# A change to a kernel

A Trainium2 kernel in raw Bass. Each change is traced through the code before it is run; then its result is given, and at the end why.

## The inputs

From the reference program:

~~~python
kernel_name = 'mk_conv_attn_hybrid_d2_conv_nhwc128_a3e8ec'
~~~

The reference program's inputs, by name, type and shape:

~~~text
x: float32 [8, 56, 56, 128]
L0_conv_w_in: float32 [128, 128]
L0_conv_b_in: float32 [128]
L0_conv_dw_w: float32 [128, 1, 3, 3]
L0_conv_dw_b: float32 [128]
L0_conv_bn_g: float32 [128]
L0_conv_bn_b: float32 [128]
L0_conv_bn_m: float32 [128]
L0_conv_bn_v: float32 [128]
L0_conv_w_off: float32 [128, 72]
L0_conv_b_off: float32 [72]
L0_conv_w_msk: float32 [128, 36]
L0_conv_b_msk: float32 [36]
L0_conv_w_out: float32 [128, 128]
L0_conv_b_out: float32 [128]
L0_conv_ln1_g: float32 [128]
L0_conv_ln1_b: float32 [128]
L0_conv_w_fc1: float32 [128, 512]
L0_conv_b_fc1: float32 [512]
L0_conv_w_fc2: float32 [512, 128]
L0_conv_b_fc2: float32 [128]
L0_conv_ln2_g: float32 [128]
L0_conv_ln2_b: float32 [128]
L0_conv_gamma1: float32 [128]
L0_conv_gamma2: float32 [128]
L1_attn_Wq: float32 [128, 128]
L1_attn_Wk: float32 [128, 128]
L1_attn_Wv: float32 [128, 128]
L1_ffn_router_w: float32 [128, 8]
L1_ffn_router_b: float32 [8]
L1_ffn_expert_w: float32 [8, 128, 128]
L1_ffn_expert_b: float32 [8, 128]
~~~

## The kernel

This version passes the check below. Parts that the changes do not touch are left out, as marked.

~~~python
from contextlib import ExitStack
import concourse.bass as bass
from concourse import mybir
F32 = mybir.dt.float32
I32 = mybir.dt.int32
U32 = mybir.dt.uint32
ALU = mybir.AluOpType
ACT = mybir.ActivationFunctionType
AX = mybir.AxisListType
C = 128
IMG = 56
PAD = IMG + 2
TOK = IMG * IMG
ROWS = 8
CH = ROWS * IMG
NJ = IMG // ROWS
TT = 112
NT = CH // TT
G = 4
CG = C // G
P9 = 9
GP = G * P9
CORNERS = 4
POS = IMG + 1
BLK = 7
SLOTS2 = 7
CONV_AFTER = 2
PARTS = ((0, 4), (4, BLK))
TABLES = 3
LEAD = 8
FIRST = 1
PRIMED = 16
RING = 4
HID = 4 * C
NH = HID // C
NE = 8
NEG = -1.0e30
PT_BANKS = (6, 3)
FC1_BANKS = (6, 3)
K_BANK = 6
ROUTE_BANK = 3
# ... lines 42 to 48 stand in the diff
VALID = DY - 1
NB = (POS + 2 * VALID - 1) // (2 * VALID)
# ... lines 51 to 57 stand in the diff
        self.eng, self.sem, self.n = eng, sem, 0
    def did(self, ins):
        ins.then_inc(self.sem, 1)
        self.n += 1
        return ins
    def wait(self):
        self.eng.wait_ge(self.sem, self.n)
    def restart(self):
        self.wait()
        self.eng.sem_clear(self.sem)
        self.n = 0
def per_parity(j):
    return (NJ + 1) // 2 if j % 2 == 0 else NJ // 2
def build(nc, x, w, consts, out):
    N = x.shape[0]
    NTOK = N * TOK
    TILES = NTOK // 128
    SLOTS = TILES // BLK
    PAIR_TILES = 2 * TOK // 128
    PAIRS = N // 2
    CHUNKS = N * NJ
    assert N % 2 == 0 and PAIRS >= 3 and TILES % RING == 0 and TILES == PAIRS * SLOTS2 * BLK
    table = nc.dram_tensor("column_table", (TABLES * POS * G * PAD, 2 * CG), F32).ap()
# ... lines 81 to 83 left out
    row_d = nc.dram_tensor("dense_rows", (N * NJ, DENSE, ROWS_KEPT, CH), F32).ap()
    ctx = ExitStack()
    def sb(name, shape, dt=F32):
        return ctx.enter_context(nc.sbuf_tensor(name, shape, dt))
    def sem(name):
        return ctx.enter_context(nc.semaphore(name))
    with ctx:
        bank = [ctx.enter_context(nc.psum_tensor(f"bank{i}", [128, 512], F32)) for i in range(8)]
# ... lines 92 to 97 left out
        w_fc2 = sb("w_fc2", [C, NH, C])
        b_fc1 = sb("b_fc1", [C, NH])
# ... lines 100 to 110 left out
        ln_a = sb("ln_a", [128, 2, C])
        ln_c = sb("ln_c", [128, 2, C])
        b_rt = sb("b_rt", [TT, NE])
        b_om = sb("b_om", [TT, 3 * GP])
        grid = sb("grid", [TT, 2, NT, GP])
        gidx = sb("gidx", [TT, NT * GP])
        ioff = sb("ioff", [TT, N])
        causal = sb("causal", [TT, CH])
        lower = sb("lower", [TT, NE * NE])
        xin = sb("xin", [TT, 2, NT, C])
        xpad = sb("xpad", [C, PAD, PAD])
        xflat = sb("xflat", [C, 2, CH])
        proj = sb("proj", [TT, 2, NT, C])
        hT = sb("hT", [C, 2, CH])
        idx_s = sb("idx_s", [TT, NT * GP], U32)
        wts_s = sb("wts_s", [TT, NT * GP * CORNERS])
        dcol = sb("dcol", [128, NB + 2])
        w_out4 = sb("w_out4", [128, C])
        stripes = sb("stripes", [2 * PAD, NB, DY * CG])
        drow = sb("drow", [TT, DENSE, ROWS_KEPT, NT])
        dtmp = sb("dtmp", [TT, 4, DENSE, NT])
        dint = sb("dint", [TT, DENSE, NT], I32)
# ... lines 133 to 141 stand in the diff
        x0 = ring[0:TT].rearrange("p r e c -> p (r e c)")[:, 0:NJ * NT * C]\
            .rearrange("p (j t c) -> p j t c", j=NJ, c=C)
        proj0 = ring[0:TT].rearrange("p r e c -> p (r e c)")[:, NJ * NT * C:2 * NJ * NT * C]\
            .rearrange("p (j t c) -> p j t c", j=NJ, c=C)
        idx_r = sb("idx_r", [128, RING, GP], U32)
        wts_r = sb("wts_r", [128, RING, GP * CORNERS])
        y = sb("y", [128, 2, C])
        yT = sb("yT", [128, 128])
        z = sb("z", [128, BLK, C])
        x1 = sb("x1", [128, BLK, C])
        st = sb("st", [128, BLK, 6])
        mv = sb("mv", [128, BLK, 2])
        nwt = sb("nwt", [128, 6, BLK])
        seed = sb("seed", [128, BLK], I32)
        tin = sb("tin", [TT, 2, NT, C])
        xn = sb("xn", [TT, NT, C])
        xnT = sb("xnT", [C, CH])
        qT = sb("qT", [C, CH])
        kT = sb("kT", [C, NJ, CH])
        v = sb("v", [TT, NJ * NT, C])
        cmax = sb("cmax", [TT, NJ])
        nmax = sb("nmax", [TT, 1])
        rsum = sb("rsum", [TT, 2, NJ])
        rinv = sb("rinv", [TT, 2])
        pT = sb("pT", [TT, 2, NT, TT])
        t1 = sb("t1", [TT, NT, C])
        lg = sb("lg", [TT, NT, NE])
        cmp1, cmp2 = (pT[:, k].rearrange("p t k -> p (t k)")[:, 0:NT * NE * NE]
                      .rearrange("p (t a b) -> p t a b", t=NT, a=NE) for k in range(2))
        rank = sb("rank", [TT, NT * NE])
        gate = sb("gate", [TT, NT, NE])
        sred = sb("sred", [TT, 3, NT])
# ... lines 174 to 179 stand in the diff
            arena[0:TT, 2 * ng * k:2 * ng * (k + 1)].rearrange("p (a e) -> p a e", a=2) for k in range(5))
        rnd = arena[0:TT, 10 * ng:12 * ng].bitcast(I32).rearrange("p (a e) -> p a e", a=2)
        spot = arena[0:TT, 12 * ng:13 * ng]
# ... lines 183 to 191 stand in the diff
        cst_in = sem("cst_in")
        border_out = sem("border_out")
        x_in = [sem(f"x_in{i}") for i in range(2)]
        table_out = [sem(f"table_out{i}") for i in range(2)]
        iw_out = [sem(f"iw_out{i}") for i in range(2)]
        iw_in = sem("iw_in")
        passed = sem("passed")
        table_zeroed = sem("table_zeroed")
        x0_in = [sem(f"x0_in{j}") for j in range(NJ)]
        ident_in = sem("ident_in")
        w_in_in = sem("w_in_in")
        b_in_in = sem("b_in_in")
        cols_in = sem("cols_in")
        w_om_in = sem("w_om_in")
        b_om_in = sem("b_om_in")
        gathered = [sem(f"gathered{i}") for i in range(RING)]
        xb_in = [sem(f"xb_in{i}") for i in range(2)]
        tok_out = [sem(f"tok_out{i}") for i in range(2)]
        tok_in = [sem(f"tok_in{i}") for i in range(2)]
        o_out = sem("o_out")
        d_rows_out = sem("d_rows_out")
        d_rows_in = sem("d_rows_in")
# ... lines 214 to 280 left out
        dve_steps = sem("dve_steps")
# ... lines 282 to 284 left out
        table_v = table.rearrange("(n y g x) (b d) -> n y g x b d", n=TABLES, y=POS, g=G, x=PAD, b=2)
        table_r = table.rearrange("(n y g x) d -> n y g x d", n=TABLES, y=POS, g=G, x=PAD)
# ... lines 287 to 292 left out
        x_slot = x_tok.rearrange("(s k p) c -> s p k c", k=BLK, p=128)
        tok_slot = tok_d.rearrange("(s k p) c -> s p k c", k=BLK, p=128)
# ... lines 295 to 298 left out
        def zero_borders(eng, n, count):
# ... lines 300 to 302 left out
            for x_ in (0, PAD - 1):
# ... lines 304 to 316 left out
        def follows(k):
            return k % BLK not in (k0 for k0, _ in PARTS)
# ... lines 319 to 324 left out
        def keys(j, c, q):
            return (q + 1) * TT if c == j else CH
# ... lines 327 to 338 left out
        def timeline(eng, first_image, tile, attention, experts_front, mlp, dense):
            def attended(p, a):
                return 2 * p + a // NJ, a % NJ
            def slots(p):
                fixed = isinstance(p, int)
                for n in range(SLOTS2):
# ... lines 345 to 348 left out
                    for h, (k0, k1) in enumerate(PARTS):
                        att = not (fixed and p == 0 and n == 0 and h == 0)
                        i, j = attended(p, 2 * n - 1 + h)
                        now, then = (
# ... lines 353 to 362 left out
                        if att:
                            attention(i, j, h, s, (p, fronts[h]), first, second, extra, now)
                        else:
                            tile(*first)
                            dense(now)
                            tile(*second)
                            tile(*extra)
                        experts_front((i, j) if att else None, (p, fronts[h]) if live[h] else None, third,
                                      2 * s + h, g if att else 0, now)
                        if last:
                            tile(p, n, k1 - 1)
# ... lines 374 to 386 left out
        def _(sp):
# ... lines 388 to 421 left out
            def load_stripes(i):
# ... lines 423 to 425 left out
                sp.wait_ge(d_kept, FIRST + DENSE * i * NJ)
                sp.sem_inc(passed, 1)
                for b in range(2):
                    n = (STRIPES - b + 1) // 2
                    for pair in range(2):
                        y0 = VALID * b + 2 * pair
                        sp.dma_start(stripes[b * PAD:(b + 1) * PAD, 0:n, pair * 2 * CG:(pair + 1) * 2 * CG],
                                     table_r[i % TABLES, y0:y0 + 2 * VALID * (n - 1) + 1:2 * VALID, G - 1]
                                     .rearrange("k x d -> x k d")).then_inc(d_stripes_in, 16)
            def load_rows(i, j, gd, fronts):
                p, f = fronts_done(fronts)
                sp.wait_ge(d_kept, FIRST + DENSE * gd)
# ... lines 438 to 442 left out
                sp.wait_ge(d_rows_out, gd * 16 + 16)
                sp.sem_inc(passed, 1)
                for k in range(DENSE):
                    sp.dma_start(rows[k].rearrange("p a n -> p (a n)"),
                                 row_d[gd, k, 0:2].rearrange("a n -> (a n)").partition_broadcast(2 * PAD))\
                        .then_inc(d_rows_in, 16)
                    for dy in range(DY):
                        sp.dma_start(row_wts[k][dy * CG:(dy + 1) * CG], row_d[gd, k, 2 + dy].partition_broadcast(CG))\
                            .then_inc(d_rows_in, 16)
            def dense(now):
                load_rows(*dense_chunk(*now), (0, LEAD))
# ... lines 454 to 469 left out
            def load_residual(s, half):
                k0, k1 = PARTS[half]
                sp.dma_start(x1[:, k0:k1, :], x_slot[s, :, k0:k1]).then_inc(xb_in[half], 16)
# ... lines 473 to 503 left out
            def tile(p, n, k):
                t = n * BLK + k + RING
# ... lines 506 to 515 left out
            def attention(i, j, h, s, fronts, first, second, extra, now):
# ... lines 517 to 522 left out
            def mlp(s, n, half, last, fronts, n_att, then):
                k0, k1 = PARTS[half]
                if then:
                    i, j, gd = dense_chunk(*then)
                    if j == 0:
                        load_stripes(i)
                    load_rows(i, j, gd, fronts)
                sp.wait_ge(x2_made, FIRST + 2 * s + half + 1)
                sp.sem_inc(passed, 1)
                sp.dma_start(tok_slot[s, :, k0:k1], z[:, k0:k1, :]).then_inc(tok_out[half], 16)
# ... lines 533 to 540 left out
            def experts_front(unit, ahead, third, s, n_att, now):
# ... lines 542 to 553 left out
        def _(pool):
            def const(dst, src):
                pool.dma_start(dst, src).then_inc(cst_in, 16)
# ... lines 557 to 601 left out
            for n in range(TABLES):
                with pool.Fori(ends[n - 1] if n else 0, ends[n]) as q:
                    fill_ring(q, table[0:(n + 1) * POS * G * PAD])
# ... lines 605 to 607 left out
        def _(act):
# ... lines 609 to 618 left out
            def tile(p, n, k):
                if follows(k):
                    turned_tile(p * PAIR_TILES + n * BLK + k - 1)
# ... lines 622 to 624 left out
            def keep_weights(p, n, k):
                t = p * PAIR_TILES + n * BLK + k
# ... lines 627 to 635 left out
            def mlp(s, n, half, last, fronts, n_att, then):
                k0, k1 = PARTS[half]
                cols_ = (k1 - k0) * 128
                turned_tile(s * BLK + k1 - 1)
                act.wait_ge(x1_turned, FIRST + s * 2 + half + 1)
                act.activation(x1T[:, 0:cols_], bank[half][:, 0:cols_], ACT.Copy).then_inc(x1T_kept, 1)
                act.wait_ge(fc2_made, FIRST + s * 2 + half)
                for c in range(NH):
                    act.wait_ge(fc1_made, FIRST + s * (2 * NH) + half * NH + c + 1)
                    act.activation(hid[:, c, 0:cols_], bank[FC1_BANKS[c % 2]][:, 0:cols_], ACT.Gelu,
                                   bias=b_fc1[:, c:c + 1]).then_inc(hid_kept, 1)
            def hats(gd, stage):
                sample, pair = stage // (NB // 2), stage % (NB // 2)
                if pair == 0:
                    act.wait_ge(d_placed, FIRST + DENSE * gd + sample + 1)
                for k in (2 * pair, 2 * pair + 1):
                    if stage:
                        act.wait_ge(d_summed, FIRST + (DENSE * gd + sample) * NB + k - 1)
                    act.activation(hat[k % 2], place[sample], ACT.Abs, bias=dcol[0:2 * PAD, k:k + 1]).then_inc(d_distance, 1)
                act.wait_ge(d_distance, FIRST + DENSE * gd * NB + 2 * stage + 2)
                act.activation(hats2, hats2, ACT.Relu, bias=dcol[0:2 * PAD, NB:NB + 1], scale=-1.0)\
                    .then_inc(d_hat_made, 1)
            def dense(now):
                for stage in range(STAGES):
                    hats(dense_chunk(*now)[2], stage)
            def attention(i, j, h, s, fronts, first, second, extra, now):
                g = i * NJ + j
                gd = dense_chunk(*now)[2] if now else 0
                if now:
                    for stage in range(EARLY):
                        hats(gd, stage)
                act.wait_ge(xn_turned, FIRST + g + 1)
                act.activation(xnT[:, :], bank[XN_BANK][:, 0:CH], ACT.Copy).then_inc(xnT_kept, 1)
                act.wait_ge(qkv_made, FIRST + g * 3 + 1)
                act.activation(qT[:, :], bank[1][:, 0:CH], ACT.Copy, scale=float(C) ** -0.5).then_inc(qkv_kept, 1)
                act.wait_ge(qkv_made, FIRST + g * 3 + 2)
                if j == 0:
                    act.wait_ge(pv_made, FIRST + units(i, 0, 0))
                act.activation(kT[:, j], bank[K_BANK][:, 0:CH], ACT.Copy).then_inc(qkv_kept, 1)
                act.wait_ge(qkv_made, FIRST + g * 3 + 3)
                act.activation(v[:, NT * j:NT * (j + 1), :],
                               bank[3][0:TT, :].rearrange("p (t c) -> p t c", t=NT), ACT.Copy)\
                    .then_inc(qkv_kept, 1)
                if first:
                    tile(*first)
# ... lines 681 to 687 stand in the diff
                        act.wait_ge(t1_made, FIRST + qg - 1)
                    def exponentials(c):
                        n = keys(j, c, q)
                        act.activation(S[:, c, 0:n], S[:, c, 0:n], ACT.Exp, bias=nmax[:, 0:1],
                                       accum_out=rsum[:, q % 2, c:c + 1]).then_inc(p_made, 1)
                    for c in range(min(2, j + 1)):
                        exponentials(c)
                    for c in range(j + 1):
                        if c % 2 == 0:
                            act.wait_ge(p_turned, FIRST + u0 + c + 1)
                            act.wait_ge(pv_made, FIRST + u0 + max(c - 1, 0))
                            n = keys(j, c, q)
                            act.activation(pT[:, 0, 0:n // TT],
# ... lines 701 to 708 stand in the diff
                        tile(*extra)
            def keep_turned(i, c):
                act.wait_ge(f_turned, FIRST + i * NJ + c + 1)
                act.activation(xpad[:, 1 + ROWS * c:1 + ROWS * (c + 1), 1:1 + IMG],
                               bank[1][:, 0:CH].rearrange("c (h w) -> c h w", w=IMG), ACT.Copy)\
                    .then_inc(f_padded, 1)
                act.wait_ge(f_projected, FIRST + i * NJ + max(c - 1, 0))
                act.activation(xflat[:, c % 2].rearrange("c (t r w) -> c r t w", t=NT, w=IMG),
                               bank[1][:, 0:CH].rearrange("c (r t w) -> c r t w", t=NT, w=IMG), ACT.Copy)\
                    .then_inc(f_flat, 1)
            def first_image():
                for c in range(NJ):
                    keep_turned(0, c)
                    if c == CONV_AFTER:
                        hidden(0, 0)
                    if c == NJ - 2:
                        mask_exponentials(0, 0)
                act.wait_ge(consts_made, 3)
            def hidden(fi, fj):
                act.wait_ge(f_convolved, FIRST + fi * NJ + fj + 1)
                act.wait_ge(f_logits, FIRST + fi * NJ + max(fj - 1, 0))
                act.activation(hT[:, fj % 2], bank[1][:, 0:CH], ACT.Gelu,
# ... lines 731 to 734 left out
            def experts_front(unit, ahead, third, s, n_att, now):
                if ahead:
                    p, f = ahead
                    fi, fj = 2 * p + f // NJ, f % NJ
                    if not (isinstance(p, int) and p == 0 and f < LEAD):
                        act.wait_ge(d_kept, FIRST + DENSE * (p * (2 * NJ) + f - LEAD + 2))
# ... lines 741 to 745 left out
                if unit:
# ... lines 747 to 749 left out
                    act.activation(xnT[:, :], bank[0][:, 0:CH], ACT.Copy).then_inc(xmT_kept, 1)
# ... lines 751 to 754 left out
                if unit:
# ... lines 756 to 758 left out
                    for m in range(2 * NT):
                        t, half = m // 2, m % 2
                        if m == 2:
                            act.wait_ge(gate_turned, FIRST + g + 1)
                            act.activation(gT[:, :], bank[0][0:NE, 0:CH], ACT.Copy).then_inc(gT_kept, 1)
# ... lines 764 to 766 left out
                        for e in range(4):
                            ins = act.activation(
                                picked[:, t % 2, 4 * half + e], bank[EXPERT_BANKS[m % 3]][0:TT, e * C:(e + 1) * C],
                                ACT.Copy, scale=gate[:, t, 4 * half + e:4 * half + e + 1])
                        ins.then_inc(picked_made, 1)
            timeline(act, first_image, tile, attention, experts_front, mlp, dense)
        @block.vector
        def _(dve):
# ... lines 775 to 802 left out
            def layer_norm(src, dst, n, p, eps):
# ... lines 804 to 810 left out
                for k in range(n - 1):
                    step.did(dve.tensor_scalar(dst[:, k, :], src[:, k, :], mv[0:p, k, 0:1], r[:, k:k + 1],
                                               ALU.subtract, ALU.mult))
                return dve.tensor_scalar(dst[:, n - 1, :], src[:, n - 1, :], mv[0:p, n - 1, 0:1], r[:, n - 1:n],
                                         ALU.subtract, ALU.mult)
            for edge in (0, PAD - 1):
# ... lines 817 to 852 left out
            def keep_z(s, k):
                t = s * BLK + k
                for half, (k0, k1) in enumerate(PARTS):
                    if k == k0:
# ... lines 857 to 859 left out
            def multiply(p, n, k):
                t = p * PAIR_TILES + n * BLK + k
                r = t % RING
                dve.wait_ge(tile_ready, t + 2)
                dve.wait_ge(y_turned, FIRST + t - (1 if k % BLK else 0))
# ... lines 865 to 870 left out
            def sum_up(p, n, k):
                t = p * PAIR_TILES + n * BLK + k
                dve.wait_ge(weighted, FIRST + t + 1)
                dve.sem_inc(dve_passed, 1)
                step.restart()
                products = ring[:, bass.ds(t % RING, 1)].rearrange("p o e c -> p (o e) c")
                whole = (G - 1) * P9 * CORNERS
                step.did(dve.tensor_reduce(
                    y[:, k % BLK % 2, 0:(G - 1) * CG].rearrange("p (g c) -> p g c", g=G - 1),
                    products[:, 0:whole].rearrange("p (g e) c -> p g c e", g=G - 1), AX.X, ALU.add))
                dve.tensor_reduce(
                    y[:, k % BLK % 2, (G - 1) * CG:], products[:, whole:].rearrange("p e c -> p c e"), AX.X, ALU.add)\
                    .then_inc(y_made, 1)
                if follows(k):
                    keep_z(p * SLOTS2 + n, k - 1)
                step.wait()
                dve.wait_ge(y_made, FIRST + t + 1)
                dve.sem_inc(ring_free, 1)
            def tile(p, n, k):
                multiply(p, n, k)
                sum_up(p, n, k)
            def mlp(s, n, half, last, fronts, n_att, then):
# ... lines 893 to 899 stand in the diff
                        step.did(dve.bn_stats(st[:, k, :], z[:, k, :]))
                    step.wait()
                    for k in range(k0, k1):
                        step.did(dve.bn_aggr(mv[:, k, :], st[:, k, :]))
                    step.wait()
                    for k in range(k0, k1):
                        step.did(dve.scalar_tensor_tensor(z[:, k, :], z[:, k, :], mv[:, k, 0:1], ln_a[:, k_],
# ... lines 907 to 913 stand in the diff
                    return ins
                dve.wait_ge(xb_in[half], s * 16 + 16)
                step.did(shifted(0))
                keep_z(s, k1 - 1)
                dve.wait_ge(z_kept, FIRST + s * BLK + k1)
                normed_and_added(x1, 0).then_inc(x1_made, 1)
                dve.wait_ge(x1_made, FIRST + s * 2 + half + 1)
                step.did(shifted(1))
                dve.wait_ge(fc2_made, FIRST + s * 2 + half + 1)
                dve.tensor_tensor(z[:, k0:k1, :],
                                  bank[4 + half][:, 0:nk * C].rearrange("p (k c) -> p k c", c=C),
                                  b_fc2[:, :].unsqueeze(1).broadcast_to([128, nk, C]), ALU.add)\
                    .then_inc(m_kept, 1)
                dve.wait_ge(m_kept, FIRST + s * 2 + half + 1)
                normed_and_added(z, 1).then_inc(x2_made, 1)
                step.restart()
            def set_places(gd):
                dve.wait_ge(d_rows_in, (gd + 1) * (16 * DENSE * (1 + DY)))
                for k in range(DENSE):
                    step.did(dve.tensor_scalar(rows[k][:, 0], rows[k][:, 0], dcol[0:2 * PAD, NB + 1:NB + 2], 1.0,
                                               ALU.subtract, ALU.min))
                step.wait()
                for k in range(DENSE):
                    dve.scalar_tensor_tensor(place[k], rows[k][:, 0], -1.0, rows[k][:, 1], ALU.max, ALU.add)\
                        .then_inc(d_placed, 1)
            def keep_part(p, f, sample):
                gd = dense_chunk(p, f)[2]
                dve.wait_ge(d_summed, FIRST + (DENSE * gd + sample + 1) * NB)
                if sample == 0:
                    if not (isinstance(p, int) and p == 0 and f < 2):
                        dve.wait_ge(z_made, FIRST + p * PAIR_TILES + (f - 2) // 2 * BLK + (BLK if f % 2 else PARTS[0][1]))
                    dve.tensor_tensor(part[:, f % 2], bank[0][:, 0:CH], row_wts[0], ALU.mult).then_inc(d_kept, 1)
                else:
                    dve.wait_ge(d_kept, FIRST + DENSE * gd + sample)
                    step.did(dve.tensor_tensor(row_wts[sample], bank[0][:, 0:CH], row_wts[sample], ALU.mult))
                    step.wait()
                    dve.tensor_tensor(part[:, f % 2], part[:, f % 2], row_wts[sample], ALU.add).then_inc(d_kept, 1)
            def dense(now):
                set_places(dense_chunk(*now)[2])
                for k in range(DENSE):
                    keep_part(*now, k)
            def attention(i, j, h, s, fronts, first, second, extra, now):
# ... lines 956 to 959 left out
                if now:
                    set_places(dense_chunk(*now)[2])
# ... lines 962 to 967 left out
                def chunk_max(q, c):
                    u0 = units(i, j, q)
                    if c < j:
                        dve.wait_ge(s_made, FIRST + u0 + c + 1)
                        dve.wait_ge(p_turned, FIRST + (units(i, j, q - 1) + c + 1 if q else u0))
                        dve.tensor_scalar(S[:, c], bank[4 + c % 2][0:TT, 0:CH], 1.0, None, ALU.mult, ALU.max,
# ... lines 974 to 981 left out
                        dve.wait_ge(s_masked, FIRST + g * NT + q + 1)
                        step.did(dve.tensor_reduce(cmax[:, j:j + 1], S[:, j, 0:n], AX.X, ALU.max))
                def row_max(q):
                    step.wait()
                    dve.wait_ge(s_copied, FIRST + units_below(i, j, q) + j)
                    dve.wait_ge(p_made, FIRST + units(i, j, q))
                    dve.tensor_reduce(nmax[:, 0:1], cmax[:, 0:j + 1], AX.X, ALU.max, negate=True)\
                        .then_inc(max_made, 1)
                    dve.wait_ge(max_made, FIRST + g * NT + q + 1)
                for c in range(j + 1):
                    chunk_max(0, c)
                row_max(0)
                for q in range(NT):
                    u0 = units(i, j, q)
                    for c in range(j + 1):
                        if c % 2:
                            dve.wait_ge(p_turned, FIRST + u0 + c + 1)
                            dve.wait_ge(pv_made, FIRST + u0 + c - 1)
                            n = keys(j, c, q)
                            dve.tensor_copy(pT[:, 1, 0:n // TT],
                                            bank[3][0:TT, 0:n].rearrange("p (t k) -> p t k", k=TT))\
# ... lines 1003 to 1010 stand in the diff
                    step.did(dve.tensor_reduce(rinv[:, 0:1], rsum[:, q % 2, 0:j + 1], AX.X, ALU.add))
                    step.wait()
                    step.did(dve.reciprocal(rinv[:, 1:2], rinv[:, 0:1]))
                    step.wait()
                    dve.wait_ge(pv_made, FIRST + u0 + j + 1)
                    dve.scalar_tensor_tensor(t1[:, q, :], bank[1][0:TT, 0:C], rinv[:, 1:2], tin[:, buf, q, :],
                                             ALU.mult, ALU.add).then_inc(t1_made, 1)
                    if second and q == 0:
                        multiply(*second)
                    if second and q == 1:
                        sum_up(*second)
                    if extra and q == 2:
                        multiply(*extra)
                    if extra and q == 3:
                        sum_up(*extra)
                step.restart()
            def keep_projected(i, c):
                dve.wait_ge(f_projected, FIRST + i * NJ + c + 1)
                target = proj[:, c % 2]
                if isinstance(i, int) and i == 0:
                    target = proj0[:, c]
# ... lines 1032 to 1047 left out
            def front_positions(i, j):
# ... lines 1049 to 1075 left out
                step.did(dve.scalar_tensor_tensor(spot, low[:, 1], float(G * PAD), low[:, 0], ALU.mult, ALU.add))
# ... lines 1077 to 1107 left out
            def dense_rows(i, j):
# ... lines 1109 to 1132 left out
                for k in range(DENSE):
# ... lines 1134 to 1162 left out
                step.did(dve.scalar_tensor_tensor(
                    gate[:, :, :].rearrange("p t e -> p (t e)"), rank[:, :], 2.0,
                    lg[:, :, :].rearrange("p t e -> p (t e)"), ALU.is_lt, ALU.mult))
                step.wait()
                step.did(dve.tensor_reduce(sred[:, 1], gate[:, :, :], AX.X, ALU.add))
                step.wait()
                step.did(dve.reciprocal(sred[:, 2], sred[:, 1]))
                step.wait()
                dve.tensor_tensor(gate[:, :, :], gate[:, :, :],
                                  sred[:, 2].unsqueeze(2).broadcast_to([TT, NT, NE]), ALU.mult)\
                    .then_inc(gate_made, 1)
            def add_experts(g):
                dve.wait_ge(experts_summed, FIRST + g * NT + NT)
                dve.tensor_tensor(o[:, :, :], bank[ROUTE_BANK][0:TT, :].rearrange("p (t c) -> p t c", t=NT),
                                  t1[:, :, :], ALU.add).then_inc(experts_read, 1)
                dve.wait_ge(experts_read, FIRST + g + 1)
                dve.sem_inc(o_made, 1)
            def experts_front(unit, ahead, third, s, n_att, now):
                if unit:
                    i, j = unit
                    g = i * NJ + j
                    dve.wait_ge(t1_made, FIRST + g * NT + NT)
# ... lines 1185 to 1191 stand in the diff
                if third:
                    multiply(*third)
                if ahead:
                    for c in turned_in(fi, fj):
                        keep_projected(fi, c)
                    front_positions(fi, fj)
                if unit:
                    route(g)
                if third:
                    sum_up(*third)
                if ahead:
                    front_weights(fi, fj)
                if unit:
                    add_experts(g)
                step.restart()
            timeline(dve, first_image, tile, attention, experts_front, mlp, dense)
        @block.tensor
        def _(pe):
            primed(pe, (f_turned, f_projected, f_convolved, f_logits, y_turned, z_made, x1_turned, fc1_made,
                        fc2_made, xn_turned, qkv_made, s_made, p_turned, pv_made, xm_turned, route_made,
                        gate_turned, experts_made, experts_summed, d_summed))
            def banks_left(fronts, n_mlp, n_att):
# ... lines 1214 to 1221 left out
            def sum_columns(i, gd, stage):
                sample, pair = stage // (NB // 2), stage % (NB // 2)
                if stage == 0:
                    pe.wait_ge(d_stripes_in, (i + 1) * 64)
                elif pair == 0:
                    pe.wait_ge(d_kept, FIRST + DENSE * gd + sample)
                pe.wait_ge(d_hat_made, FIRST + gd * STAGES + stage + 1)
                for k in (2 * pair, 2 * pair + 1):
                    high = min(STRIPES - 2 * k, 2) * PAD
                    pe.matmul(bank[0][:, 0:CH], stripes[0:high, k, :], hat[k % 2][0:high],
                              start=(k == 0), stop=(k == NB - 1)).then_inc(d_summed, 1)
            def dense(now):
                i, _, gd = dense_chunk(*now)
                for stage in range(STAGES):
                    sum_columns(i, gd, stage)
                pe.wait_ge(d_kept, FIRST + DENSE * (gd + 1))
            def project(s, k):
                t = s * BLK + k
# ... lines 1240 to 1243 left out
                pe.wait_ge(d_kept, FIRST + DENSE * (2 * s + (1 if k < PARTS[0][1] - 1 else 2)))
                pe.matmul(bank[7][:, 128:128 + C], yT[:, :], w_out[:, :], start=True, stop=False)
                p0 = k * 128
                if p0 // CH == (p0 + 127) // CH:
                    ins = pe.matmul(bank[7][:, 128:128 + C], part[:, p0 // CH, p0 % CH:p0 % CH + 128], w_out4[:, :],
                                    start=False, stop=True)
                else:
                    pe.matmul(bank[7][0:CH - p0, 128:128 + C], part[:, 0, p0:CH], w_out4[:, :], start=False, stop=True)
                    ins = pe.matmul(bank[7][CH - p0:128, 128:128 + C], part[:, 1, 0:128 - (CH - p0)], w_out4[:, :],
                                    start=False, stop=True)
                ins.then_inc(z_made, 1)
            def mlp(s, n, half, last, fronts, n_att, then):
                k0, k1 = PARTS[half]
                cols_ = (k1 - k0) * 128
                project(s, k1 - 1)
                banks_left(fronts, s * 2 + half, n_att)
                pe.wait_ge(x1_made, FIRST + s * 2 + half + 1)
                for k in range(k0, k1):
                    ins = pe.transpose(bank[half][:, (k - k0) * 128:(k - k0 + 1) * 128], x1[:, k, :], ident[:, :])
                ins.then_inc(x1_turned, 1)
                pe.wait_ge(x1T_kept, FIRST + s * 2 + half + 1)
                for c in range(NH):
                    pe.wait_ge(hid_kept, FIRST + s * (2 * NH) + max(half * NH + c - 1, 0))
                    pe.matmul(bank[FC1_BANKS[c % 2]][:, 0:cols_], w_fc1[:, c * C:(c + 1) * C], x1T[:, 0:cols_],
                              start=True, stop=True).then_inc(fc1_made, 1)
                pe.wait_ge(hid_kept, FIRST + s * (2 * NH) + (half + 1) * NH)
                for k in range(k0, k1):
                    for c in range(NH):
                        ins = pe.matmul(bank[4 + half][:, (k - k0) * C:(k - k0 + 1) * C],
                                        hid[:, c, (k - k0) * 128:(k - k0 + 1) * 128], w_fc2[:, c, :],
                                        start=(c == 0), stop=(c == NH - 1))
                ins.then_inc(fc2_made, 1)
            def attention(i, j, h, s, fronts, first, second, extra, now):
                g = i * NJ + j
                if now:
                    di, _, gd = dense_chunk(*now)
                banks_left(fronts, s * 2 + h, g)
                if now:
                    for stage in range(EARLY):
                        sum_columns(di, gd, stage)
                pe.wait_ge(xn_made, FIRST + g + 1)
                for t in range(NT):
                    ins = pe.transpose(bank[XN_BANK][:, t * TT:(t + 1) * TT], xn[:, t, :], ident[0:TT, 0:TT])
                ins.then_inc(xn_turned, 1)
                pe.wait_ge(xnT_kept, FIRST + g + 1)
                pe.matmul(bank[1][:, 0:CH], wq[:, :], xnT[:, :], start=True, stop=True).then_inc(qkv_made, 1)
                pe.matmul(bank[K_BANK][:, 0:CH], wk[:, :], xnT[:, :], start=True, stop=True).then_inc(qkv_made, 1)
                for t in range(NT):
                    ins = pe.matmul(bank[3][0:TT, t * C:(t + 1) * C], xnT[:, t * TT:(t + 1) * TT], wv[:, :],
                                    start=True, stop=True)
                ins.then_inc(qkv_made, 1)
# ... lines 1295 to 1297 left out
                    if c < 2:
                        pe.wait_ge(s_masked, FIRST + g * NT + q)
                    if j:
                        pe.wait_ge(s_copied, FIRST + units_below(i, j, q) + max(c - 1, 0))
                    pe.matmul(bank[4 + c % 2][0:TT, 0:keys(j, c, q)], qT[:, q * TT:(q + 1) * TT],
                              kT[:, c, 0:keys(j, c, q)],
                              start=True, stop=True).then_inc(s_made, 1)
                def turn(q, c):
                    pe.wait_ge(p_made, FIRST + units(i, j, q) + c + 1)
                    pe.wait_ge(pT_kept[c % 2], FIRST + units_of(c % 2, i, j, q) + c // 2)
                    for t in range(keys(j, c, q) // TT):
                        ins = pe.transpose(bank[PT_BANKS[c % 2]][0:TT, t * TT:(t + 1) * TT],
                                           S[:, c, t * TT:(t + 1) * TT], ident[0:TT, 0:TT])
                    ins.then_inc(p_turned, 1)
                for c in range(min(2, j + 1)):
                    scores(0, c)
                if first:
                    tile(*first)
                for c in range(2, j + 1):
                    scores(0, c)
                for q in range(NT):
                    turn(q, 0)
# ... lines 1320 to 1326 stand in the diff
                            if q + 1 < NT:
                                scores(q + 1, c + 1)
                        pe.wait_ge(pT_kept[c % 2], FIRST + units_of(c % 2, i, j, q) + c // 2 + 1)
                        if c == 0:
                            pe.wait_ge(t1_made, FIRST + g * NT + q)
                        nt = keys(j, c, q) // TT
                        for t in range(nt):
# ... lines 1334 to 1341 stand in the diff
                        tile(*extra)
            def turn_x(i, c):
                if isinstance(i, int) and i == 0:
                    source = x0[:, c]
                    pe.wait_ge(x0_in[c], 16)
                else:
                    source = xin[:, c % 2]
                    pe.wait_ge(x_in[c % 2], ((i - 1) * per_parity(c) + c // 2) * 16 + 16)
                pe.wait_ge(f_flat, FIRST + i * NJ + c)
                for t in range(NT):
                    ins = pe.transpose(bank[1][:, t * TT:(t + 1) * TT], source[:, t, :], ident[0:TT, 0:TT])
                ins.then_inc(f_turned, 1)
            def project_x(i, c):
                pe.wait_ge(f_flat, FIRST + i * NJ + c + 1)
                first = isinstance(i, int) and i == 0
                pe.wait_ge(f_proj_kept, FIRST + i * NJ + (max(c - 1, 0) if first else c))
                for t in range(NT):
                    ins = pe.matmul(bank[proj_bank(i, c)][0:TT, t * C:(t + 1) * C], xflat[:, c % 2, t * TT:(t + 1) * TT],
                                    w_in[:, :], start=True, stop=True)
                ins.then_inc(f_projected, 1)
            def first_image():
                pe.wait_ge(ident_in, 16)
# ... lines 1364 to 1378 left out
            def convolve(fi, fj):
                for k in range(P9):
                    dy, dx = k // 3, k % 3
                    ins = pe.matmul(bank[1][:, 0:CH], diag[:, k, :],
                                    xpad[:, ROWS * fj + dy:ROWS * fj + dy + ROWS, dx:dx + IMG],
                                    start=(k == 0), stop=(k == P9 - 1))
                ins.then_inc(f_convolved, 1)
            def find_logits(fi, fj):
                pe.wait_ge(f_hidden, FIRST + fi * NJ + fj + 1)
                for t in range(NT):
                    ins = pe.matmul(bank[0][0:TT, t * C:t * C + 3 * GP], hT[:, fj % 2, t * TT:(t + 1) * TT],
                                    w_om[:, :], start=True, stop=True)
                ins.then_inc(f_logits, 1)
            def experts_front(unit, ahead, third, s, n_att, now):
# ... lines 1393 to 1411 left out
                if unit:
                    pe.wait_ge(xm_made, FIRST + g + 1)
                    pe.wait_ge(d_kept, FIRST + DENSE * dense_done(s + 2))
                    if ahead:
                        pe.wait_ge(f_logits_read, FIRST + fi * NJ + fj)
                    for t in range(NT):
                        ins = pe.transpose(bank[0][:, t * TT:(t + 1) * TT], xn[:, t, :], ident[0:TT, 0:TT])
                    ins.then_inc(xm_turned, 1)
# ... lines 1420 to 1432 left out
                for t in range(NT):
                    ins = pe.matmul(bank[ROUTE_BANK][0:TT, t * NE:(t + 1) * NE], xnT[:, t * TT:(t + 1) * TT], w_rt[:, :],
                                    start=True, stop=True)
                ins.then_inc(route_made, 1)
# ... lines 1437 to 1445 left out
                for t in range(NT):
                    ins = pe.transpose(bank[0][0:NE, t * TT:(t + 1) * TT], gate[:, t, :], ident[0:TT, 0:TT])
                ins.then_inc(gate_turned, 1)
# ... lines 1449 to 1452 left out
                def sum_experts(t):
# ... lines 1454 to 1456 left out
                    for e in range(NE):
                        ins = pe.matmul(total, ident[0:TT, 0:TT], picked[:, t % 2, e], start=False, stop=(e == NE - 1))
                    ins.then_inc(experts_summed, 1)
# ... lines 1460 to 1473 left out
def shape_constants(n_images):
# ... lines 1475 to 1480 left out
    gidx = np.tile((e // P9 * PAD).astype(np.float32), (TT, NT))
    ioff = np.tile((np.arange(n_images) % TABLES * POS * G * PAD).astype(np.float32), (TT, 1))
    causal = np.where(np.arange(CH)[None, :] <= p[:, None] + 3 * TT, 0.0, NEG).astype(np.float32)
    row = np.arange(128)
    dense = np.ones((128, NB + 2), np.float32)
    dense[:, 0:NB] = -APART * (2 * np.arange(NB)[None, :] + row[:, None] // PAD)
    dense[:, NB + 1] = row % PAD
# ... lines 1488 to 1512 left out
~~~

## The check

Each version is built for the chip and then run in the instruction-level simulator with its race detector on. The run must end, and the outputs must be finite and agree with the reference within bounds. A version can fail by a data race, a semaphore race, a deadlock, NaN or inf, wrong values, a read of memory that it has not written, or a refusal by the build. The simulator fills memory that was never written with NaN and refuses most reads of bytes that still belong to an earlier tile.

## Change 1, to the kernel above

~~~diff
--- before.py
+++ after.py
@@ -42,7 +42,7 @@
 WTS_BANK = 2
 EXPERT_BANKS = (4, 5, 6)
 MAGIC = 1597463007.0 - 2.0 ** 22 - 2.0 ** 30
-DENSE = 2
+DENSE = 3
 FETCHED = GP - DENSE
 XN_BANK = 5
 DY = 4
@@ -51,7 +51,7 @@
 STRIPES = (POS + VALID - 1) // VALID
 APART = 2.5
 ROWS_KEPT = 2 + DY
-EARLY = 2
+EARLY = 3
 STAGES = DENSE * (NB // 2)
 class Steps:
     def __init__(self, eng, sem):
@@ -133,9 +133,7 @@
         part = sb("part", [128, 2, CH])
         rows_b = sb("rows_b", [2 * PAD, 2, CH])
         wts_b = sb("wts_b", [128, CH])
-        rows = (xflat[0:2 * PAD], rows_b[:, :, :])
-        place = (hT[0:2 * PAD, 1], rows_b[:, 0])
-        row_wts = (hT[:, 0], wts_b[:, :])
+        wts_c = sb("wts_c", [128, CH])
         hats2 = xflat[0:2 * PAD].rearrange("p a n -> p (a n)")
         hat = (xflat[0:2 * PAD, 0], xflat[0:2 * PAD, 1])
         ring = sb("ring", [128, RING, FETCHED * CORNERS, CG])
@@ -174,6 +172,10 @@
         gT = qT[0:NE]
         o = xn
         arena = sb("arena", [128, 14 * NT * GP + 3 * NT * G + 2 * NE * C])
+        rows_c = arena[0:2 * PAD, NJ * CH:(NJ + 2) * CH].rearrange("p (a n) -> p a n", a=2)
+        rows = (xflat[0:2 * PAD], rows_b[:, :, :], rows_c)
+        place = (hT[0:2 * PAD, 1], rows_b[:, 0], rows_c[:, 0])
+        row_wts = (hT[:, 0], wts_b[:, :], wts_c[:, :])
         S = arena[0:TT, 0:NJ * CH].rearrange("p (c n) -> p c n", c=NJ)
         ng = NT * GP
         pos, above, low, frac, my = (
@@ -183,9 +185,9 @@
         msk = arena[0:TT, 13 * ng:14 * ng]
         mred = arena[0:TT, 14 * ng:14 * ng + 3 * NT * G].rearrange("p (a e) -> p a e", a=3)
         hid = arena[:, 0:NH * 512].rearrange("p (m n) -> p m n", m=NH)
-        x1T = arena[:, NH * 512:NH * 512 + BLK * 128]
+        x1T = arena[:, NH * 512:NH * 512 + PARTS[0][1] * 128]
         gamma = z[:, 0:2, :]
-        x1s = arena[:, NH * 512 + BLK * 128:NH * 512 + 2 * BLK * 128].rearrange("p (k c) -> p k c", k=BLK)
+        x1s = arena[:, NH * 512 + PARTS[0][1] * 128:NH * 512 + 2 * PARTS[0][1] * 128].rearrange("p (k c) -> p k c", k=PARTS[0][1])
         picked = arena[0:TT, 14 * ng + 3 * NT * G:].rearrange("p (b e c) -> p b e c", b=2, c=C)
         wts_p = bank[WTS_BANK][:, 0:GP * CORNERS]
         zeros = v[0:PAD, 0:2, :].rearrange("p g d -> p (g d)")
@@ -681,7 +683,7 @@
                 for q in range(NT):
                     u0, e0, qg = units(i, j, q), units_of(0, i, j, q), g * NT + q
                     if now:
-                        hats(gd, EARLY + 2 * q)
+                        hats(gd, EARLY + 3 * q)
                     act.wait_ge(max_made, FIRST + qg + 1)
                     act.wait_ge(s_copied, FIRST + units_below(i, j, q) + j)
                     if q >= 2:
@@ -701,8 +703,10 @@
                                            bank[6][0:TT, 0:n].rearrange("p (t k) -> p t k", k=TT), ACT.Copy).then_inc(pT_kept[0], 1)
                         if c + 2 <= j:
                             exponentials(c + 2)
-                        if now and c == j // 2:
-                            hats(gd, EARLY + 2 * q + 1)
+                        if now and c == j // 3:
+                            hats(gd, EARLY + 3 * q + 1)
+                        if now and c == 2 * j // 3:
+                            hats(gd, EARLY + 3 * q + 2)
                     if q == 1 and second:
                         tile(*second)
                     if q == 3 and extra:
@@ -893,7 +897,7 @@
                 k0, k1 = PARTS[half]
                 nk = k1 - k0
                 def shifted(k_):
-                    return dve.tensor_tensor(x1s[:, k0:k1, :], x1[:, k0:k1, :],
+                    return dve.tensor_tensor(x1s[:, 0:nk, :], x1[:, k0:k1, :],
                                              ln_c[:, k_].unsqueeze(1).broadcast_to([128, nk, C]), ALU.add)
                 def normed_and_added(dst, k_):
                     for k in range(k0, k1):
@@ -907,7 +911,7 @@
                                                           ALU.subtract, ALU.mult))
                     r = rsqrt(mv[:, k0:k1, 1], nk, 128, 1e-5, nwt)
                     for k in range(k0, k1):
-                        ins = dve.scalar_tensor_tensor(dst[:, k, :], z[:, k, :], r[:, k - k0:k - k0 + 1], x1s[:, k, :],
+                        ins = dve.scalar_tensor_tensor(dst[:, k, :], z[:, k, :], r[:, k - k0:k - k0 + 1], x1s[:, k - k0, :],
                                                        ALU.mult, ALU.add)
                         if k < k1 - 1:
                             step.did(ins)
@@ -1003,8 +1007,10 @@
                                 .then_inc(pT_kept[1], 1)
                         if q + 1 < NT:
                             chunk_max(q + 1, c)
-                        if now and q == 1 and c == 0:
+                        if now and q == 0 and c == j // 3:
                             keep_part(*now, 0)
+                        if now and q == 2 and c == 0:
+                            keep_part(*now, 1)
                     if q + 1 < NT:
                         row_max(q + 1)
                     dve.wait_ge(p_made, FIRST + u0 + j + 1)
@@ -1185,7 +1191,7 @@
                     dve.wait_ge(xn_turned, FIRST + g + 1)
                     layer_norm(t1, xn, NT, TT, 1e-5).then_inc(xm_made, 1)
                     if now:
-                        keep_part(*now, 1)
+                        keep_part(*now, 2)
                 if ahead:
                     p, f = ahead
                     fi, fj = 2 * p + f // NJ, f % NJ
@@ -1320,7 +1326,7 @@
                     if q + 1 < NT:
                         scores(q + 1, 0)
                     if now:
-                        sum_columns(di, gd, EARLY + 2 * q)
+                        sum_columns(di, gd, EARLY + 3 * q)
                     for c in range(j + 1):
                         if c < j:
                             turn(q, c + 1)
@@ -1334,8 +1340,10 @@
                             ins = pe.matmul(bank[1][0:TT, 0:C], pT[:, c % 2, t], v[:, NT * c + t],
                                             start=(c == 0 and t == 0), stop=(c == j and t == nt - 1))
                         ins.then_inc(pv_made, 1)
-                        if now and c == j // 2:
-                            sum_columns(di, gd, EARLY + 2 * q + 1)
+                        if now and c == j // 3:
+                            sum_columns(di, gd, EARLY + 3 * q + 1)
+                        if now and c == 2 * j // 3:
+                            sum_columns(di, gd, EARLY + 3 * q + 2)
                     if q == 1 and second:
                         tile(*second)
                     if q == 3 and extra:
~~~

### Trace

1. The hunks, in order.
   - DENSE goes 2→3, so FETCHED goes 34→33.
   - EARLY goes 2→3.
   - New `wts_c`; the tuples `rows`, `place` and `row_wts` move down and gain a third entry.
   - `rows_c` is `arena` columns 3136..4032.
   - `x1T` and `x1s` shrink to four tiles each.
   - ACT: `hats` run three stages per q.
   - DVE: `x1s` is indexed from 0.
   - DVE: `keep_part` 0 sits at q 0, 1 at q 2, and 2 in `experts_front`.
   - PE: `sum_columns` run three stages per q.

2. Counts. NT = 448/112 = 4 and GP = 36. VALID = 3, so NB = (57+5)//6 = 10. STAGES = 3·5 = 15. The issued stages are 0..2 early, then 3,4,5 / 6,7,8 / 9,10,11 / 12,13,14, so each runs once, in the same order on ACT and PE. Sample 0 is stages 0..4, sample 1 is 5..9, sample 2 is 10..14.

3. Space per partition. `wts_c` adds 1792 bytes, `drow` 96, `dtmp` 64 and `dint` 16. The ring loses 4·4·32·4 = 2048, for a net change of −80. `row_d` grows in DRAM only. `x0` and `proj0` need 7168 columns of the ring's 4·132·32 = 16896. In `sum_up`, `whole` = 108 and `products[:, whole:]` holds 24 entries: six fetched samples of the last group, which matches 9−3.

4. Arena map. Size is 2016+48+2048 = 4112. S is 0..3136 and the front scratch is 0..2064. `hid` is 0..2048, `x1T` 2048..2560, `x1s` 2560..3072, `picked` 2064..4112 and `rows_c` 3136..4032. `rows_c` clears S, `hid`, `x1T` and `x1s`. The old `x1s` (2944..3840) would have met it, which is why it moved. Only `picked` overlaps `rows_c`.

5. Does `picked` destroy `rows_c` while it is needed? `place[2]` is last read by ACT in `hats` for stage 14, at q = 3. ACT writes `picked` later, in `experts_front`, behind its own wait on `d_distance` in `hats`, which covers that read. The half `rows_c[:, 1]` is read by DVE in `set_places`, and ACT passes `act.wait_ge(d_placed, FIRST + DENSE * gd + sample + 1)` before stage 10. The weights sit in `wts_c`, outside the arena. No live value is lost.

6. Does the DMA into `rows_c` come before PE has read `picked`? `load_rows` is issued in SP's `mlp`, after `experts_front` of the same half. Its printed waits, `d_kept` at FIRST+DENSE·gd and `d_rows_out`, do not cover `sum_experts`: `keep_part(*now, 2)` precedes `route`. What would cover it is a wait of SP on `o_made`, raised by DVE after `experts_summed`. SP's `experts_front` (542 to 553) and lines 438 to 442 are left out. `o` has to be stored once per unit, and o_made exists for that, but the printed lines do not show the waiter. This stays the one open item; no printed line shows a race.

7. Do `x1T` and `x1s` hold the data? The halves have 4 and 3 tiles, so `cols_` is at most 512 and fits the 512 columns of `x1T`. `x1s[:, 0:nk]` is written by `shifted` and read as `x1s[:, k - k0]`, so the indices agree. `shifted(1)` overwrites what the first normalisation read, after `dve.wait_ge(x1_made, ...)`. The second half's `shifted(0)` reuses the first half's columns on DVE, with a whole attention and its step waits between. S and `picked` already overlapped the old range in part; DVE has waited `experts_summed` in `add_experts` before `mlp`. The last `x1s` read now lies under S chunk 6, whose first writer is DVE itself, many waited steps later. Nothing is left unordered.

8. Hat slots. `hats` waits `d_summed` for (3gd+sample)·10 + k − 1, which is the matmul two positions back in the same slot. For sample 1, k = 0 that is the ninth matmul of sample 0, the last user of slot 0. `hat` lies over `rows[0]`, already consumed once `d_placed` for sample 0 has risen.

9. Bank 0 between samples. PE's stage 5 waits `d_kept` ≥ FIRST+3gd+1, and stage 10 waits +2. DVE supplies the first at q 0, c = j//3 and the second at q 2, c = 0. Sample 2 is kept in `experts_front` after +2, and PE's transpose into bank 0 waits `d_kept` in multiples of DENSE.

10. Deadlock, j = 0, q = 0? PE runs turn(0,0), scores(1,0), stage 3, pv, stage 4, then waits for `keep_part` 0. DVE runs chunk_max(1,0), whose scores are issued, then waits for stage 4. ACT gives hats 3, the exponential, the pT copy, hats 4, then hats 5, which needs only stage 4's first matmul. It moves.

11. j = 3, q = 0: DVE stops at c = 1 after copying pT and chunk_max(1,1). PE at c = 1 needs turn(0,2), which needs ACT's exponential 2, issued at c = 0. It also needs scores(1,2), whose `s_copied` bound is one copy, already made. Stage 4 follows. For j = 6, DVE stops at c = 2. PE's scores(1,3) needs two copies of q 1, made at c 0 and 1. Its stage 5 is at c = 4, and scores(1,4) needs three copies, all before the stop. No cycle.

12. q = 2: PE issues stage 9 before its c loop and stage 10 at c = j//3. DVE at c = 0 does chunk_max(3,0) and keeps sample 1. ACT issues hats 9 at the head of q. For j = 0 all sit at c = 0: stage 9, pv, then stage 10 waiting on DVE, which needs only stage 9. Clear.

13. `keep_part` 0 moved from q 1 to q 0: is `part[:, f % 2]` still being read? Its `z_made` wait moves with it. Could that wait need a projection PE issues only later, in `tile(*second)` after q 1? The counts asked end at tile 4 or 7 of slot (f−2)//2, the tiles closed by `project(s, k1 - 1)` in an `mlp`. The assignment of `now` is left out. But `project` at `second` needs its chunk fully kept, and the current chunk's last part comes only in `experts_front`, so `now` runs ahead; the required tiles then belong to a finished `mlp`.

14. Row loads: `set_places` waits (gd+1)·16·3·5 = 240 per chunk. SP issues 3·(1+4) DMAs of 16 each, which is 240. For k = 2, both operations stay inside `rows_c` from partition 0, with a `step.wait()` between them. In `keep_part` 2 bank 0 is the only PSUM operand. These are legal.

15. Weighing. Stages, counts, aliases and wait cycles all close in the printed lines. The riskiest new access is the DMA into `rows_c` over `picked`. For the reads by DVE and ACT, the `d_kept` and `d_placed` waits close it; for PE's reads it leans on SP having followed `o_made`, in lines left out. With no fault shown, the forecast is that the version passes, with a data race at that place as the main alternative.

Verdict before the run: it passes the check (chance of passing: 73 in 100).

### Result

The version passed the check. It also gave the right result on a Trainium2 chip.

## Why change 1 passed

A near version failed with a data race:

~~~text
RaceCondition: Single-core race (core 0)
WRITE(arena) without proper synchronization with prior op READ(arena) which is DVE instruction #463, but this WRITE is only synchronized with DVE instructions through #437. The current op is SDMA packets on HWDGE queue of SP (qSPDynamicHW) engines 0,1,2,3 (#147 on engine 0).
[cut]
~~~

From that version to this one:

~~~diff
--- before.py
+++ after.py
@@ -186,7 +186,7 @@
         mred = arena[0:TT, 14 * ng:14 * ng + 3 * NT * G].rearrange("p (a e) -> p a e", a=3)
         hid = arena[:, 0:NH * 512].rearrange("p (m n) -> p m n", m=NH)
-        x1T = arena[:, NH * 512:NH * 512 + BLK * 128]
+        x1T = arena[:, NH * 512:NH * 512 + PARTS[0][1] * 128]
         gamma = z[:, 0:2, :]
-        x1s = arena[:, NH * 512 + BLK * 128:NH * 512 + 2 * BLK * 128].rearrange("p (k c) -> p k c", k=BLK)
+        x1s = arena[:, NH * 512 + PARTS[0][1] * 128:NH * 512 + 2 * PARTS[0][1] * 128].rearrange("p (k c) -> p k c", k=PARTS[0][1])
         picked = arena[0:TT, 14 * ng + 3 * NT * G:].rearrange("p (b e c) -> p b e c", b=2, c=C)
         wts_p = bank[WTS_BANK][:, 0:GP * CORNERS]
@@ -898,5 +898,5 @@
                 nk = k1 - k0
                 def shifted(k_):
-                    return dve.tensor_tensor(x1s[:, k0:k1, :], x1[:, k0:k1, :],
+                    return dve.tensor_tensor(x1s[:, 0:nk, :], x1[:, k0:k1, :],
                                              ln_c[:, k_].unsqueeze(1).broadcast_to([128, nk, C]), ALU.add)
                 def normed_and_added(dst, k_):
@@ -912,5 +912,5 @@
                     r = rsqrt(mv[:, k0:k1, 1], nk, 128, 1e-5, nwt)
                     for k in range(k0, k1):
-                        ins = dve.scalar_tensor_tensor(dst[:, k, :], z[:, k, :], r[:, k - k0:k - k0 + 1], x1s[:, k, :],
+                        ins = dve.scalar_tensor_tensor(dst[:, k, :], z[:, k, :], r[:, k - k0:k - k0 + 1], x1s[:, k - k0, :],
                                                        ALU.mult, ALU.add)
                         if k < k1 - 1:
~~~

`rows_c` is `arena` columns 3136 to 4032. SP's `mlp` issues `load_rows(i, j, gd, fronts)` before `sp.wait_ge(x2_made, ...)`, so that DMA can land while DVE is still normalising and reading `x1s`. The line that keeps this right is the new `x1s`: it starts at 2048 + 512 = 2560 and ends at 3072, which is 64 columns below `rows_c`. The index `k - k0` keeps the second half's three tiles inside the same four slots.

In the near version `x1s` covered 2944 to 3840 and was indexed by `k`. Its tiles 1 to 6 therefore met `rows_c`. The message reports an SP DMA WRITE to `arena` against a DVE READ, #463, with ordering only through #437. The printed SP code writes `arena` through `rows[2]`. Its 116 partitions give k = 4 by the Trainium skill's DMA page (the largest divisor up to 16), which matches engines 0,1,2,3. The read is likely the `scalar_tensor_tensor` that takes `x1s[:, k, :]`; the message does not name it.

The deciding rule comes from the message and the code: a DMA write needs a wait that covers another engine's last read of the same bytes, or else different bytes.

The trace in hindsight. The forecast was right. Step 4 decided it: it placed the old `x1s` at 2944..3840, across `rows_c`, and the new one below it.

Step 10 is false in "hats 5, which needs only stage 4's first matmul". Stage 5 also issues k = 1, whose wait counts all ten matmuls of sample 0, so it needs both matmuls of stage 4. PE issues these before it stops, so the conclusion stands.

Step 6 rested on left-out SP lines for the wait on `o_made`. Step 13 rested partly on inference, since the assignment of `now` is left out. The pass settles both doubts for the simulator's checks. The chip run shows a right result there and proves no ordering.

To carry over. When a new DMA target is carved out of a shared scratch buffer, list the column range of every alias and compare it with what other engines may still be reading when the DMA is issued. Here the DMA is issued ahead of the wait for the normalisation, so only disjoint columns keep it safe.
